# A change to a kernel

A Trainium2 kernel in raw Bass. Each change is traced through the code before it is run; then its result is given, and at the end why.

## The inputs

From the reference program:

~~~python
kernel_name = 'mk_flamingo_gated_d2_seqx_r4_d2bd43'
~~~

The reference program's inputs, by name, type and shape:

~~~text
x: float32 [128, 128, 256]
ctx_1024: float32 [128, 128, 256]
mask_BxSxS2_ik1: int32 [128, 128, 128]
g_xattn: float32 [2]
g_ffn: float32 [2]
L0_ffn_kernel: bfloat16 [256, 256]
L0_ffn_input_scale: float32 [1]
L0_ffn_kernel_scale: float32 [1]
L0_ffn_bias: bfloat16 [256]
L1_xattn_Wq: float32 [256, 256]
L1_xattn_bq: float32 [256]
L1_xattn_Wk: float32 [256, 256]
L1_xattn_bk: float32 [256]
L1_xattn_Wv: float32 [256, 256]
L1_xattn_bv: float32 [256]
L1_xattn_Wo: float32 [256, 256]
L1_xattn_bo: float32 [256]
L1_ffn_weight: float32 [256, 256]
L1_ffn_gamma: float32 [256]
L1_ffn_beta: float32 [256]
~~~

## The kernel

This version passes the check below. Parts that the changes do not touch are left out, as marked.

~~~python
from contextlib import ExitStack
import concourse.bass as bass
from concourse import mybir
FP32 = mybir.dt.float32
BF16 = mybir.dt.bfloat16
I32 = mybir.dt.int32
U32 = mybir.dt.uint32
ALU = mybir.AluOpType
ACT = mybir.ActivationFunctionType
AX = mybir.AxisListType
P = 128
D = 256
H = 16
DH = D // H
G = 4
HG = H // G
DC = D // P
VW = DH + 1
RING = 4
UNROLL = 2 * RING
EPS = 1e-5
SCALE = float(DH) ** -0.5
MASKED = -float(2 ** 100)
ROUND = 1.5 * 2.0 ** 23
# ... lines 25 to 29 left out
EXPONENT = 0x7F800000
QMAX = 127.0
THRESHOLD = 0.7
def build(nc, x, ctx, mask, g_xattn, g_ffn, f8_kernel, in_scale, kernel_scale, f8_bias,
          wq, bq, wk, bk, wv, bv, wo, bo, w_tern, gamma, beta, out):
    NB = x.shape[0]
# ... lines 36 to 39 left out
    def rows(v):
        return v.rearrange("(a n) -> a n", a=1).partition_broadcast(P)
    stack = ExitStack()
    with stack:
        def sb(name, shape, dt):
            return stack.enter_context(nc.sbuf_tensor(name, shape, dt))
        def ps(name, shape, dt):
            return stack.enter_context(nc.psum_tensor(name, shape, dt))
        def sem(name):
            return stack.enter_context(nc.semaphore(name))
        X = sb("X", [P, NB * D], FP32)
# ... lines 51 to 66 left out
        eps_col = sb("eps_col", [P, 2], FP32)
        shift4 = sb("shift4", [P, NB], FP32)
        rstd4 = sb("rstd4", [P, NB], FP32)
        absmax = sb("absmax", [P, NB], FP32)
        U = [sb(f"U{n}", [P, 4, P], FP32)[:, :, :] for n in range(RING)]
        UM = [sb(f"UM{n}", [P, 4, 2, P], FP32)[:, :, :, :] for n in range(RING)]
# ... lines 73 to 80 left out
        V = [sb(f"V{n}", [P, H, VW], FP32) for n in range(RING)]
# ... lines 82 to 90 left out
        nmax = sb("nmax", [P, H], FP32)
        rden = sb("rden", [P, H], FP32)
        attn = sb("attn", [P, D], FP32)
        ff_xy = sb("ff_xy", [P, 2, D], BF16)
# ... lines 95 to 114 left out
        q_eo = [UM[n // 2][:, n % 2 * DC:(n % 2 + 1) * DC, :, :] for n in range(RING)]
        c_x = [a_probs[n // 2][:, n % 2 * HG:(n % 2 + 1) * HG, :].rearrange("p h t -> p (h t)") for n in range(RING)]
        c_f = [UM[n // 2][:, n % 2 * DC:(n % 2 + 1) * DC, :, :] for n in range(RING)]
        c_qT = [t[:, 0:DC, :].rearrange("p c t -> p (c t)").bitcast(BF16).rearrange("p (c b t) -> p c b t", c=DC, b=2)
                for t in U]
        gb_T = sb("gb_T", [P, 2, DC], FP32)
        max_pair = ps("bank_max", [P, 2, HG, P], FP32)
        exp_pair = ps("bank_exp", [P, 2, HG, P], FP32)
        bank_max = [max_pair[:, n, :, :] for n in range(2)]
        bank_exp = [exp_pair[:, n, :, :] for n in range(2)]
# ... lines 125 to 135 left out
        CONSTS = 19
# ... lines 137 to 160 left out
        a_in_out = sem("a_in_out")
        a_masked = sem("a_masked")
        a_v_made = sem("a_v_made")
        a_max_scores = sem("a_max_scores")
# ... lines 165 to 168 left out
        a_scores = sem("a_scores")
        a_probs_made = sem("a_probs_made")
        a_attn_made = sem("a_attn_made")
        a_attn_out = sem("a_attn_out")
        a_attn_back = sem("a_attn_back")
        a_attn_normed = sem("a_attn_normed")
        a_x_added = sem("a_x_added")
        a_fx_made = sem("a_fx_made")
# ... lines 177 to 180 left out
        a_fq_Td = sem("a_fq_Td")
        a_fq_out = sem("a_fq_out")
        a_fy_made = sem("a_fy_made")
        a_y_out = sem("a_y_out")
# ... lines 185 to 229 left out
        A_LO, A_HI = -7, NB + 9
        A_ALONE = NB - 1
        AB = A_ALONE + 7
        B_ALONE = A_HI - AB
        B_LO, B_HI = -7, NB + 8
        def step_of(run, i):
            run(i, i % UNROLL, lambda off: 0 <= i + off < NB)
        def both_passes(run_a, run_b, settle=lambda: None):
            for i in range(A_LO, A_ALONE):
# ... lines 239 to 246 left out
            for i in range(B_ALONE, B_HI):
                step_of(run_b, i)
                if i < 9 or i >= NB - 8:
                    settle()
        def steps_c(run, lo, hi):
            for i in range(lo, hi):
                run(i, i % RING, lambda off: 0 <= i + off < NB // 2)
        def xs(b):
            return X[:, b * D:(b + 1) * D]
        def xs2(b):
            return X[:, b * D:(b + 2) * D]
        x_view = X[:, :].rearrange("p (b n) -> p b n", n=D)
        def col(t, b):
            return t[:, b:b + 1]
        def x_landed(b):
            return x_in[b % UNROLL], 16 * (b // UNROLL + 1)
        def ctx_landed(b, again):
            return ctx_in[b % RING], 16 * (again * NB // RING + b // RING + 1)
        def ctx_T_landed(b):
            return ctx_T_out[b % RING], 16 * (b // RING + 1)
        def upto(n):
            return min(max(n, 0), NB)
        def a_stats_by(i):
            return 2 * upto(i + 6) + 2 * upto(i - 2)
        def b_stats_by(i):
            return 2 * upto(i - 4) + 2 * upto(i + 8)
        def mask_landed(b):
            return mask_in[b % 2], 16 * (b // 2 + 1)
        @block.sync
        def _(sp):
# ... lines 277 to 288 left out
            for n, w in enumerate((wq, wk, wv, wo, w_tern)):
                sp.dma_start(X[:, (NB - 10 + 2 * n) * D:(NB - 8 + 2 * n) * D].rearrange("p (c n) -> p c n", c=DC),
                             w.rearrange("(c p) n -> p c n", p=P)).then_inc(weights_in, 16)
            def step_a(i, k, live):
# ... lines 293 to 304 left out
            def step_b(i, k, live):
                if live(4):
                    if i < 0:
                        sp.wait_ge(a_v_made, NB + i + 1)
                        sp.wait_ge(*ctx_T_landed(NB + i))
                    else:
                        sp.wait_ge(b_v_proj, i + 1)
                    sp.dma_start(a_ctx[k % RING], out_d[:, i + 4, :]).then_inc(ctx_in[k % RING], 16)
                if live(3):
                    if live(1):
                        sp.wait_ge(b_mask_made, i + 2)
                    sp.dma_start(mask_i[(k + 1) % 2], mask_d[:, i + 3, :]).then_inc(mask_in[(k + 1) % 2], 16)
# ... lines 317 to 321 left out
            sp.wait_ge(pass_end, 5)
            for i in range(NB // 2):
                sp.wait_ge(c_x_done, i + 1)
                sp.dma_start(out_d[:, 2 * i:2 * i + 2, :], x_view[:, 2 * i:2 * i + 2, :]).then_inc(stored[i % RING], 16)
            for n in range(RING):
                sp.wait_ge(stored[n], 16 * (NB // 2 // RING))
        @block.gpsimd
        def _(pool):
            own = [0]
            def mine(ins):
                own[0] += 1
                ins.then_inc(pool_own, 1)
            def settle():
                pool.wait_ge(pool_own, own[0])
# ... lines 336 to 350 left out
            def top_of_shift(k2):
                top = a_nmax[:, k2, :].rearrange("p (i b) -> p i b", i=4)
                mine(nc.gpsimd.tensor_copy(sh_v[:, :, :, 0], top))
                settle()
                return nc.gpsimd.tensor_tensor(sh_v[:, :, :, 1], top, sh_v[:, :, :, 0], ALU.subtract)
            def step_a(i, k, live):
                odd = k % 2 == 1
                if odd and (live(3) or live(-5)):
                    s = k // 2 % 2
                    lo, hi = 0 if live(-5) else 2, 4 if live(3) else 2
                    pool.wait_ge(a_stats, a_stats_by(i - 1))
                    mine(nc.gpsimd.tensor_tensor(a_var[:, lo:hi], a_stat[:, s, lo:hi, 1],
# ... lines 363 to 371 left out
                if live(1):
# ... lines 373 to 376 left out
                    nc.gpsimd.tensor_scalar(UM[s][:, :, 1, :], U[s][:, :, :], heads_eo[:, 1:2], 0.0,
                                            ALU.mult, ALU.add).then_inc(a_masked, 1)
                if live(-3):
                    pool.wait_ge(a_attn_normed, i - 2)
                    nc.gpsimd.tensor_tensor(xs(i - 3), xs(i - 3), attn[:, :], ALU.add).then_inc(a_x_added, 1)
                if live(1):
                    nc.gpsimd.tensor_scalar(V[s][:, :, 0:DH], a_ctx[s].rearrange("p (h d) -> p h d", d=DH),
                                            gate[:, 0:1], 0.0, ALU.mult, ALU.add).then_inc(a_v_made, 1)
                if live(0):
# ... lines 386 to 390 left out
            def step_b(i, k, live):
                odd = k % 2 == 1
                s = k // 2 % 2
                if odd and (live(5) or live(-7)):
                    lo, hi = 0 if live(-7) else 2, 4 if live(5) else 2
                    pool.wait_ge(b_stats, b_stats_by(i - 1))
                    mine(nc.gpsimd.tensor_tensor(a_var[:, lo:hi], a_stat[:, s, lo:hi, 1],
                                                 eps_col[:, 0:1].broadcast_to([P, hi - lo]), ALU.add))
                    nc.gpsimd.tensor_tensor(a_shift[:, s, lo:hi], zero_col[:, 0:1].broadcast_to([P, hi - lo]),
                                            a_stat[:, s, lo:hi, 0], ALU.subtract).then_inc(b_stats_got, 1)
                    settle()
                    mine(nc.gpsimd.tensor_tensor(a_rstd[:, s, lo:hi], a_var[:, lo:hi],
                                                 eps_col[:, 1:2].broadcast_to([P, hi - lo]), ALU.pow))
                    settle()
                    if live(-7):
                        mine(nc.gpsimd.tensor_tensor(rstd4[:, i - 7:i - 5], a_rstd[:, s, 0:2],
                                                     zero_col[:, 0:1].broadcast_to([P, 2]), ALU.add))
                        nc.gpsimd.tensor_tensor(shift4[:, i - 7:i - 5], a_shift[:, s, 0:2], a_rstd[:, s, 0:2],
                                                ALU.mult).then_inc(b_n2_ready, 1)
                    if live(5):
                        nc.gpsimd.tensor_tensor(a_shift[:, s, 2:4], a_shift[:, s, 2:4], a_rstd[:, s, 2:4], ALU.mult)\
                          .then_inc(b_n1_made, 1)
                if live(1):
                    if odd:
                        pool.wait_ge(b_qk_made, i + 3)
                    mine(nc.gpsimd.tensor_scalar(k_eo[(k + 1) % 2][:, :, 0, :], kT[(k + 1) % UNROLL], heads_eo[:, 0:1],
                                                 0.0, ALU.mult, ALU.add))
                    nc.gpsimd.tensor_scalar(k_eo[(k + 1) % 2][:, :, 1, :], kT[(k + 1) % UNROLL], heads_eo[:, 1:2], 0.0,
                                            ALU.mult, ALU.add).then_inc(b_masked, 1)
                if live(0):
                    for e in range(2):
                        mine(nc.gpsimd.tensor_scalar(q_eo[k % RING][:, :, e, :], qT[k % RING], heads_eo[:, e:e + 1], 0.0,
                                                     ALU.mult, ALU.add))
                    mine(nc.gpsimd.tensor_tensor(xs(i), xs(i), bo_bc[:, :], ALU.add))
                if live(-7):
                    pool.wait_ge(b_n2_made, i - 6)
                    mine(nc.gpsimd.tensor_tensor(n2[k % 2], n2[k % 2], gamma_bc[:, :], ALU.mult))
                    settle()
                    nc.gpsimd.tensor_tensor(n2[k % 2], n2[k % 2], beta_bc[:, :], ALU.add).then_inc(b_n2_scaled, 1)
                if live(0):
                    pool.wait_ge(b_max_made, i + 1)
                    top_of_shift(k % 2).then_inc(b_shift_made, 1)
# ... lines 433 to 439 left out
        def _(act):
# ... lines 441 to 443 left out
                act.wait_ge(set_w_T, n + 1)
                nc.scalar.activation(wT[n][:, :, :].rearrange("p c n -> p (c n)"), bank_t[n % 2][:, :], ACT.Copy)\
                  .then_inc(set_w_out, 1)
            act.wait_ge(set_w_T, 5)
            nc.scalar.activation(tern[:, :, :].rearrange("p c n -> p (c n)"), bank_t[0][:, :], ACT.Copy)\
              .then_inc(tern_made, 1)
            def attn_copy():
                return nc.scalar.activation(attn_T[:, :, :].rearrange("p g t -> p (g t)"), bank_o[:, :], ACT.Copy)
            def exp_of(n):
                return nc.scalar.activation(a_probs[n], exp_pair[:, :, :, :].rearrange("p i h t -> p (i h) t"), ACT.Exp,
                                            scale=SCALE)
            def normed(dst, b, s, n):
                return nc.scalar.activation(dst, xs(b), ACT.Identity, bias=a_shift[:, s, n:n + 1],
                                            scale=a_rstd[:, s, n:n + 1])
            def step_a(i, k, live):
                odd = k % 2 == 1
                if odd and live(2):
                    normed(a_xn[1], i + 2, (k // 2 + 1) % 2, 3).then_inc(a_xn_made, 1)
                if not odd and live(-5):
                    normed(ff_xy[:, 1, :], i - 5, (k + 7) // 2 % 2, 1).then_inc(a_fx_made, 1)
                if live(-2):
                    act.wait_ge(a_scores, 2 * (i - 2) + 1)
                    exp_of(1).then_inc(a_probs_made, 1)
                if live(1):
                    if live(-3):
                        act.wait_ge(*ctx_T_landed(i - 3))
                    act.wait_ge(a_in_Td, i + 2)
                    nc.scalar.activation(U[(k + 1) % RING][:, :, :].rearrange("p c t -> p (c t)"), bank_t[0][:, :],
                                         ACT.Copy).then_inc(a_in_out, 1)
                if live(-1):
                    act.wait_ge(a_shift_Td, i)
                    nc.scalar.activation(sh_T[(k + 1) % 2], bank_tb[1][:, 0:4 * P], ACT.Copy).then_inc(a_shift_out, 1)
                if odd and live(-9):
                    if live(-13):
                        act.wait_ge(a_y_used, (i - 13) // 2 + 1)
                    act.wait_ge(a_fy_made, (i - 9) // 2 + 1)
                    nc.scalar.activation(a_y[(k + 7) // 2 % 2].rearrange("p b n -> p (b n)"), bank_m[:, :],
                                         ACT.Copy, scale=scales[:, 3:4]).then_inc(a_y_out, 1)
                if live(-2):
                    act.wait_ge(a_scores, 2 * (i - 2) + 2)
                    exp_of(0).then_inc(a_probs_made, 1)
                if odd and (live(3) or live(-5)):
                    act.wait_ge(a_norm, (i + 3) // 2 + 1)
                if odd and live(-5):
                    if live(-7):
                        act.wait_ge(a_ff_scaled, (i - 7) // 2 + 1)
                    normed(ff_xy[:, 0, :], i - 5, k // 2 % 2, 0)
                if not odd and live(2):
                    normed(a_xn[0], i + 2, (k // 2 + 1) % 2, 2).then_inc(a_xn_made, 1)
                if not odd and live(-8):
                    act.wait_ge(a_fq_Td, (i - 8) // 2 + 1)
                    nc.scalar.activation(ff_qT2[:, :, :].rearrange("p c t -> p (c t)"), bank_tb[1][:, 4 * P:8 * P],
                                         ACT.Copy, scale=F8_UP).then_inc(a_fq_out, 1)
                if live(-2):
                    act.wait_ge(a_attn_made, i - 1)
                    attn_copy().then_inc(a_attn_out, 1)
            def exp_seed(ring):
                return nc.scalar.activation(exp_pair[:, :, :, :].rearrange("p i h t -> p (i h) t"),
                                            mask_T[ring].rearrange("p (o t) -> p o t", o=1).broadcast_to([P, H // 2, P]),
                                            ACT.Copy)
            def step_b(i, k, live):
                odd = k % 2 == 1
                if live(5) and not live(4):
                    act.wait_ge(b_primed, 1)
                if live(-2):
                    act.wait_ge(b_scores, 2 * (i - 2) + 1)
                    exp_of(1).then_inc(b_probs_made, 1)
                if live(-1):
                    act.wait_ge(b_shift_Td, i)
                    nc.scalar.activation(sh_mask_T[(k + 1) % 2], bank_tb[1][:, 0:5 * P], ACT.Copy)\
                      .then_inc(b_shift_out, 1)
                if live(-2):
                    act.wait_ge(b_probs_made, 2 * (i - 2) + 1)
                    exp_seed(k % 2).then_inc(b_exp_seeded, 1)
                if not odd and live(4):
                    act.wait_ge(b_n1_made, (i + 4) // 2 + 1)
                    for n in range(2):
                        normed(a_xn[n], i + 4 + n, (k // 2 + 1) % 2, 2 + n).then_inc(b_xn_made, 1)
                if live(-7):
                    if odd:
                        act.wait_ge(b_n2_ready, (i - 7) // 2 + 1)
                    if live(-9):
                        act.wait_ge(b_n2_used, i - 8)
                    nc.scalar.activation(n2[k % 2], xs(i - 7), ACT.Identity, bias=col(shift4, i - 7),
                                         scale=col(rstd4, i - 7)).then_inc(b_n2_made, 1)
                if live(1):
                    act.wait_ge(b_v_proj, i + 2)
                    nc.scalar.activation(V[(k + 1) % RING][:, :, 0:DH],
                                         bank_m[:, 0:D].rearrange("p (h d) -> p h d", d=DH), ACT.Copy)\
                      .then_inc(b_v_out, 1)
                if live(-2):
                    act.wait_ge(b_scores, 2 * (i - 2) + 2)
                    exp_of(0).then_inc(b_probs_made, 1)
                if live(-3):
                    act.wait_ge(b_cn_Td, i - 2)
                    nc.scalar.activation(cn_nT.rearrange("p c t -> p (c t)"), bank_t[1][:, D:2 * D], ACT.Copy)\
                      .then_inc(b_cn_out, 1)
                if live(-1):
                    if live(-2):
                        act.wait_ge(b_probs_made, 2 * (i - 2) + 2)
                    else:
                        act.wait_ge(b_shift_out, i)
                    exp_seed((k + 1) % 2).then_inc(b_exp_seeded, 1)
                if live(4):
                    act.wait_ge(b_in_Td, i + 5)
                    nc.scalar.activation(xn_T[:, :, k % 2, :], bank_t[0][:, 0:D].rearrange("p (c t) -> p c t", c=DC),
                                         ACT.Copy).then_inc(b_in_out, 1)
                if live(-2):
                    act.wait_ge(b_attn_made, i - 1)
                    attn_copy().then_inc(b_attn_out, 1)
            both_passes(step_a, step_b)
            act.drain().then_inc(pass_end, 1)
            act.wait_ge(pass_end, 5)
            def step_c(i, k, live):
                if live(0):
                    act.wait_ge(c_Td, i + 1)
                    for c in range(DC):
                        last = nc.scalar.activation(c_f[k][:, c, :, :],
                                                    bank_x[k].rearrange("p (b c t) -> p c b t", b=2, c=DC)[:, c],
                                                    ACT.Identity, bias=gb_T[:, 1, c:c + 1], scale=gb_T[:, 0, c:c + 1])
                    last.then_inc(c_out, 1)
                if live(3):
                    nc.scalar.activation(c_x[(k + 3) % RING][:, 0:D], xs(2 * i + 6), ACT.Identity,
                                         bias=col(shift4, 2 * i + 6), scale=col(rstd4, 2 * i + 6))\
                      .then_inc(c_normed, 1)
            steps_c(step_c, -3, NB // 2)
        @block.vector
        def _(vec):
            own = [0]
            def mine(ins):
                own[0] += 1
                ins.then_inc(vec_own, 1)
                return own[0]
            def settle(n=None):
                vec.wait_ge(vec_own, own[0] if n is None else n)
            v = nc.vector
            a_stats_done, b_stats_done = [0], [0]
            def a_stat_of(ins):
                a_stats_done[0] += 1
                ins.then_inc(a_stats, 1)
                return a_stats_done[0]
            def edge():
                settle()
                vec.wait_ge(a_stats, a_stats_done[0])
                if b_stats_done[0]:
                    vec.wait_ge(b_stats, b_stats_done[0])
            def b_stat_of(ins):
                b_stats_done[0] += 1
                ins.then_inc(b_stats, 1)
                return b_stats_done[0]
# ... lines 594 to 597 left out
            v.tensor_copy(bv_cols, bv_T[:, :].rearrange("p (c o) -> p c o", o=1).broadcast_to([P, DC, P]))\
             .then_inc(bv_made, 1)
            mine(v.reciprocal(scales[:, 2:3], scales[:, 0:1]))
            mine(v.reciprocal(inv_sk[:, :], scales[:, 1:2]))
            mine(v.tensor_tensor(scales[:, 3:4], scales[:, 0:1], scales[:, 1:2], ALU.mult))
            settle()
            mine(v.tensor_scalar(scales[:, 3:4], scales[:, 3:4], 1.0 / (F8_UP * F8_DOWN), None, ALU.mult))
            vec.wait_ge(ident_made, 2)
            eo = identf[:, :].rearrange("p (a e d) -> p a e d", e=2, d=DH)
            for e in range(2):
                mine(v.tensor_reduce(heads_eo[:, e:e + 1], eo[:, :, e, :], axis=AX.XY, op=ALU.max))
            def round_f8(dst, t, e):
                mine(v.tensor_scalar(e.bitcast(U32), t.bitcast(U32), EXPONENT, None, ALU.bitwise_and))
                settle()
                mine(v.tensor_scalar(e, e, F8_LEAST, F8_ROUND, ALU.max, ALU.mult))
                settle()
                mine(v.tensor_tensor(t, t, e, ALU.add))
                settle()
                return v.tensor_tensor(dst, t, e, ALU.subtract)
            for c in range(DC):
# ... lines 618 to 624 left out
                settle()
                mine(v.reciprocal(ff_t[:, :], ff_e[:, :]))
                mine(v.tensor_scalar(attn[:, :], attn[:, :], F8_DOWN, None, ALU.mult))
                settle()
                mine(v.scalar_tensor_tensor(f8_w[:, c, :], ff_t[:, :], 0.0, attn[:, :], ALU.mult, ALU.add))
                settle()
            vec.wait_ge(weights_in, 16 * 5)
            wt = X[:, (NB - 2) * D:NB * D]
            absw = scratch2[:, 2 * D:4 * D]
            mine(v.scalar_tensor_tensor(absw, wt, -1.0, wt, ALU.mult, ALU.max))
# ... lines 635 to 653 left out
            settle()
            mine(v.reciprocal(nmax[:, 6:7], nmax[:, 5:6]))
            settle()
            mine(v.tensor_tensor(alpha[:, :], bank_m[:, 2:3], nmax[:, 6:7], ALU.mult))
            vec.wait_ge(gates_made, 1)
            vec.wait_ge(bv_out, 1)
            mine(v.tensor_tensor(bo_bc[:, :], max_pair[:, 0, 0:2, :].rearrange("p h t -> p (h t)"), bo_bc[:, :], ALU.add))
            settle()
            mine(v.tensor_scalar(bo_bc[:, :], bo_bc[:, :], gate[:, 1:2], None, ALU.mult))
            settle()
            v.tensor_tensor(alpha[:, :], alpha[:, :], gate[:, 3:4], ALU.mult).then_inc(setup_done, 1)
            bank_oh = bank_o[:, :].rearrange("p (h c) -> p h c", h=H)
            def attn_scaled():
                return v.tensor_tensor(attn[:, :].rearrange("p (h d) -> p h d", d=DH), bank_oh[:, :, 0:DH],
                                       rden[:, :].rearrange("p (h o) -> p h o", o=1).broadcast_to([P, H, DH]),
                                       ALU.mult)
            def max_of(n, k2):
                return v.tensor_reduce(a_nmax[:, k2, n * H // 2:(n + 1) * H // 2],
                                       max_pair[:, :, :, :].rearrange("p i h t -> p (i h) t"), axis=AX.X,
                                       op=ALU.max, negate=True)
            def step_a(i, k, live):
                odd = k % 2 == 1
                s, n = (k + 1) // 2 % 2, (k + 1) % 2
                y = a_y[(k + 6) // 2 % 2]
                if live(0):
                    vec.wait_ge(a_max_scores, 2 * i + 1)
                    max_of(0, k % 2).then_inc(a_max_made, 1)
                if live(-3):
                    vec.wait_ge(a_attn_back, i - 2)
                    n_rden = mine(v.reciprocal(rden[:, :], bank_oh[:, :, DH]))
                if live(5):
                    vec.wait_ge(*x_landed(i + 5))
                    n_bn = a_stat_of(v.bn_stats(st6[:, :], xs(i + 5)))
                if live(-3):
                    settle(n_rden)
                    attn_scaled().then_inc(a_attn_normed, 1)
                if odd and (live(5) or live(-3)) and (live(1) or live(-7)) and not live(0):
                    vec.wait_ge(a_stats_got, (i + 1) // 2 + 1)
                if live(5):
                    vec.wait_ge(a_stats, n_bn)
                    a_stat_of(v.bn_aggr(a_stat[:, s, 2 + n, :], st6[:, :]))
                if odd and live(-7):
                    vec.wait_ge(a_fx_made, (i - 7) // 2 + 1)
                    v.tensor_scalar(a_t, ff_xy[:, :, :].rearrange("p b n -> p (b n)"), scales[:, 2:3],
                                    None, ALU.mult).then_inc(a_ff_scaled, 1)
                if not odd and live(-8):
                    if live(-10) and not live(0):
                        vec.wait_ge(a_fq_Td, (i - 10) // 2 + 1)
                    vec.wait_ge(a_grid_added, (i - 8) // 2 + 1)
                    v.tensor_tensor(ff_qq[:, :, :].rearrange("p b n -> p (b n)"), a_t, a_e, ALU.subtract)\
                     .then_inc(a_fq_made, 1)
                if live(0):
                    vec.wait_ge(a_max_scores, 2 * i + 2)
                    max_of(1, k % 2).then_inc(a_max_made, 1)
                if odd and live(-7):
                    vec.wait_ge(a_ff_scaled, (i - 7) // 2 + 1)
                    n_e = mine(v.tensor_scalar(a_e.bitcast(U32), a_t.bitcast(U32), EXPONENT, None, ALU.bitwise_and))
                if not odd and live(-10):
                    vec.wait_ge(a_y_out, (i - 10) // 2 + 1)
                    n_y = mine(v.tensor_tensor(y, y, f8_bias_bc[:, :].rearrange("p (b n) -> p b n", b=1)
                                               .broadcast_to([P, 2, D]), ALU.add))
                if live(-3):
                    vec.wait_ge(a_x_added, i - 2)
                    n_bn = a_stat_of(v.bn_stats(st6f[:, :], xs(i - 3)))
                if odd and live(-7):
                    settle(n_e)
                    v.tensor_scalar(a_e, a_e, F8_LEAST, F8_ROUND, ALU.max, ALU.mult).then_inc(a_grid_made, 1)
                if not odd and live(-10):
                    settle(n_y)
                    v.scalar_tensor_tensor(xs2(i - 10), y.rearrange("p b n -> p (b n)"), gate[:, 2:3],
                                           xs2(i - 10), ALU.mult, ALU.add).then_inc(a_y_used, 1)
                if live(-3):
                    vec.wait_ge(a_stats, n_bn)
                    a_stat_of(v.bn_aggr(a_stat[:, s, n, :], st6f[:, :]))
            def max_seed(ring):
                return v.tensor_copy(max_pair[:, :, :, :].rearrange("p i h t -> p (i h) t"),
                                     mask_b[ring].rearrange("p (o t) -> p o t", o=1).broadcast_to([P, H // 2, P]))
            def step_b(i, k, live):
                odd = k % 2 == 1
                s, n = (k + 1) // 2 % 2, (k + 1) % 2
                if live(5) and not live(4):
                    vec.wait_ge(b_primed, 1)
                if live(-4):
                    vec.wait_ge(b_y_made, i - 3)
                    v.scalar_tensor_tensor(xs(i - 4), bank_m[:, D:2 * D], gate[:, 1:2], xs(i - 4),
                                           ALU.mult, ALU.add).then_inc(b_y_added, 1)
                if live(-5):
                    vec.wait_ge(b_y_added, i - 4)
                    n_f = b_stat_of(v.bn_stats(st6_b[n][:, 6:12], xs(i - 5)))
                if live(7):
                    n_bn = b_stat_of(v.bn_stats(st6_b[n][:, 0:6], xs(i + 7)))
                if live(0):
                    vec.wait_ge(b_max_scores, 2 * i + 1)
                    n_max = mine(max_of(0, k % 2))
                    settle(n_max)
                    max_seed(k % RING).then_inc(b_max_seeded, 1)
                if live(-3):
                    vec.wait_ge(b_attn_back, i - 2)
                    mine(v.reciprocal(rden[:, :], bank_oh[:, :, DH]))
                    settle()
                    attn_scaled().then_inc(b_attn_normed, 1)
                if live(1):
                    vec.wait_ge(*mask_landed(i + 1))
                    v.tensor_scalar(mask_b[(k + 1) % RING], mask_i[(k + 1) % 2], 0.0, MASKED,
                                    ALU.is_equal, ALU.mult).then_inc(b_mask_made, 1)
                def biased(pair, part):
                    return v.tensor_tensor(pair.rearrange("p c b t -> p c (b t)"),
                                           bank_t[0][:, :].rearrange("p (c n) -> p c n", c=DC),
                                           bqk_T[:, part * DC:(part + 1) * DC].rearrange("p (c o) -> p c o", o=1)
                                           .broadcast_to([P, DC, 2 * P]), ALU.add)
                if odd and live(1) or not odd and live(2):
                    vec.wait_ge(b_qk_proj, i + 3)
                    (biased(k_pair[(k + 1) // 2 % RING], 1) if odd else biased(q_pair[(k + 2) // 2 % 2], 0))\
                        .then_inc(b_qk_made, 1)
                if odd and (live(7) or live(-5)) and (live(3) or live(-9)) and not live(0):
                    vec.wait_ge(b_stats_got, (i + 3) // 2 + 1)
                if live(-5):
                    vec.wait_ge(b_stats, n_f)
                    b_stat_of(v.bn_aggr(a_stat[:, s, n, :], st6_b[n][:, 6:12]))
                if live(7):
                    vec.wait_ge(b_stats, n_bn)
                    b_stat_of(v.bn_aggr(a_stat[:, s, 2 + n, :], st6_b[n][:, 0:6]))
                if live(-8):
                    vec.wait_ge(b_n2_scaled, i - 7)
                    v.tensor_reduce(col(absmax, i - 8), n2[(k + 1) % 2], axis=AX.X, op=ALU.max,
                                    apply_absolute_value=True).then_inc(b_n2_used, 1)
                if live(0):
                    vec.wait_ge(b_max_scores, 2 * i + 2)
                    max_of(1, k % 2).then_inc(b_max_made, 1)
                if live(1):
                    vec.wait_ge(b_mask_made, i + 2)
                    if live(0):
                        vec.wait_ge(b_max_made, i + 1)
                    max_seed((k + 1) % RING).then_inc(b_max_seeded, 1)
            both_passes(step_a, step_b, edge)
            vec.wait_ge(b_n2_used, NB)
            v.tensor_reduce(nmax[:, 0:1], absmax[:, :], axis=AX.X, op=ALU.max).then_inc(scale_in, 1)
            vec.wait_ge(scale_all, 1)
            mine(v.tensor_scalar(nmax[:, 2:3], nmax[:, 1:2], 1e-8, 1.0 / QMAX, ALU.max, ALU.mult))
            settle()
            mine(v.reciprocal(nmax[:, 3:4], nmax[:, 2:3]))
            mine(v.tensor_tensor(nmax[:, 4:5], nmax[:, 2:3], alpha[:, :], ALU.mult))
            settle()
# ... lines 797 to 802 left out
            def step_c(i, k, live):
                if live(0):
                    vec.wait_ge(c_out, i + 1)
                    v.tensor_scalar(c_qT[k].rearrange("p c b t -> p (c b t)"), c_f[k].rearrange("p c b t -> p (c b t)"),
                                    ROUND, ROUND, ALU.add, ALU.subtract).then_inc(c_q_made, 1)
                if live(-1):
                    vec.wait_ge(c_y_made, i)
                    v.scalar_tensor_tensor(xs2(2 * i - 2), bank_y[(k + 3) % RING],
                                           nmax[:, 4:5], xs2(2 * i - 2), ALU.mult, ALU.add).then_inc(c_x_done, 1)
                if live(3):
                    v.tensor_scalar(c_x[(k + 3) % RING][:, D:2 * D], xs(2 * i + 7), col(rstd4, 2 * i + 7),
                                    col(shift4, 2 * i + 7), ALU.mult, ALU.add).then_inc(c_normed_v, 1)
            steps_c(step_c, -3, NB // 2 + 1)
        @block.tensor
        def _(pe):
# ... lines 818 to 820 left out
            def weight_T(n):
                w = X[:, (NB - 10 + 2 * n) * D:(NB - 8 + 2 * n) * D]
                for ic in range(DC):
                    for oc in range(DC):
                        last = nc.tensor.transpose(
                            bank_t[n % 2][:, (ic * DC + oc) * P:(ic * DC + oc + 1) * P],
                            w[:, oc * D + ic * P:oc * D + (ic + 1) * P], identf[:, :])
                last.then_inc(set_w_T, 1)
            for n in range(4):
                if n >= 2:
                    pe.wait_ge(set_w_out, n - 1)
                weight_T(n)
            pe.wait_ge(tern_sum, 1)
            mm(bank_m[:, 0:1], ones, nmax[:, 0:1], start=True, stop=True).then_inc(tern_tot, 1)
            pe.wait_ge(tern_sum, 2)
            mm(bank_m[:, 1:3], ones, nmax[:, 3:5], start=True, stop=True).then_inc(tern_tot, 1)
            pe.wait_ge(set_w_out, 4)
            weight_T(4)
            pe.wait_ge(bv_made, 1)
            for c in range(DC):
                last = mm(max_pair[:, 0, 0:2, :].rearrange("p h t -> p (h t)"), bv_cols[:, c, :], woT[:, c, :],
                          start=c == 0, stop=c == DC - 1)
            last.then_inc(bv_out, 1)
            pe.wait_ge(setup_done, 1)
            def attn_transposes():
                for g in range(G):
                    last = nc.tensor.transpose(bank_o[:, g * P:(g + 1) * P], attn_T[:, g, :], identf[:, :])
                return last
            def add_shift(n, ring, start):
                for r in (2 * (1 - n), 2 * (1 - n) + 1):
                    last = mm(exp_pair[:, r % 2, :, :], ones_b[32 * r:32 * r + 32, :],
                              sh_T[ring][32 * r:32 * r + 32, :], start=start, stop=False, skip_group_check=True)
                return last
            def max_mm(r, c, now, start):
                return mm(max_pair[:, r % 2, 2 * c:2 * c + 2, :], now[0][32 * r:32 * r + 32, c, :],
                          now[1][32 * r:32 * r + 32, c, :, :], start=start, stop=True, skip_group_check=True)
            def exp_mm(r, c, before):
                return mm(exp_pair[:, r % 2, 2 * c:2 * c + 2, :], before[0][32 * r:32 * r + 32, c, :],
                          before[1][32 * r:32 * r + 32, c, :, :], start=False, stop=True, skip_group_check=True)
            def weigh(k4, n, c, j):
                r, e = 2 * n + j // 2, j % 2
                return mm(bank_o[32 * j:32 * j + VW, (2 * c + n) * P:(2 * c + n + 1) * P],
                          V[k4][:, 8 * c + 2 * r + e, :], a_probs[n][:, r % 2 * HG + 2 * c + e, :],
                          start=True, stop=True)
            def fill_a(i, n, k, live):
                now = (U[k % RING][:, 0:DC], UM[k % RING][:, DC:2 * DC])
                before = (U[(k + 2) % RING][:, DC:2 * DC], UM[(k + 2) % RING][:, 0:DC])
                lo, hi = 2 * n, 2 * (1 - n)
                if live(-2):
                    if n == 1:
                        pe.wait_ge(a_probs_made, 2 * (i - 2) + 1)
                    elif live(0):
                        pe.wait_ge(a_masked, i + 1)
                    add_shift(n, k % 2, True)
                elif live(0):
                    pe.wait_ge(a_masked, i + 1)
                for c in range(DC):
                    if live(0):
                        if c == 0 and n + 2 * i > 0:
                            pe.wait_ge(a_max_made, 2 * i + n)
                        max_mm(lo, c, now, True)
                        last = max_mm(lo + 1, c, now, True)
                        if c == DC - 1:
                            last.then_inc(a_max_scores, 1)
                    if live(-2):
                        exp_mm(hi, c, before)
                        last = exp_mm(hi + 1, c, before)
                        if c == DC - 1:
                            last.then_inc(a_scores, 1)
            def step_a(i, k, live):
                odd = k % 2 == 1
                fill_a(i, 0, k, live)
                if live(-3):
                    pe.wait_ge(a_attn_out, i - 2)
                    attn_transposes().then_inc(a_attn_back, 1)
                if live(1):
                    s = (k + 1) % RING
                    pe.wait_ge(a_xn_made, i + 2)
                    for n in range(DC):
                        nc.tensor.transpose(bank_t[0][:, n * P:(n + 1) * P], a_xn[(k + 1) % 2][:, n * P:(n + 1) * P],
                                            identf[:, :])
                    pe.wait_ge(*ctx_landed(i + 1, 0))
                    for n in range(DC):
                        last = nc.tensor.transpose(bank_t[0][:, (DC + n) * P:(DC + n + 1) * P],
                                                   a_ctx[s][:, n * P:(n + 1) * P], identf[:, :])
                    last.then_inc(a_in_Td, 1)
                if live(-1):
                    pe.wait_ge(a_shift_made, i)
                    for b in range(4):
                        last = nc.tensor.transpose(bank_tb[1][:, b * P:(b + 1) * P], sh[:, b * P:(b + 1) * P],
                                                   ident[:, :])
                    last.then_inc(a_shift_Td, 1)
                if odd and live(-9):
                    pe.wait_ge(a_fq_out, (i - 9) // 2 + 1)
                    for b in range(2):
                        for c in range(DC):
                            last = mm(bank_m[:, b * D:(b + 1) * D], ff_qT2[:, DC * b + c, :], f8_w[:, c, :],
                                      start=c == 0, stop=c == DC - 1)
                    last.then_inc(a_fy_made, 1)
                fill_a(i, 1, k, live)
                if live(-2):
                    if live(-3):
                        pe.wait_ge(a_attn_normed, i - 2)
                    if not live(0):
                        pe.wait_ge(a_v_made, i - 1)
                if live(-1) and not live(-2):
                    pe.wait_ge(a_shift_out, i)
                if live(-2):
                    for c in range(DC):
                        for j in range(HG):
                            if live(-1) and c == 0 and j == 1:
                                pe.wait_ge(a_shift_out, i)
                            weigh((k + 2) % RING, 1, c, j)
                if not odd and live(-8):
                    pe.wait_ge(a_fq_made, (i - 8) // 2 + 1)
                    for n in range(2 * DC):
                        last = nc.tensor.transpose(bank_tb[1][:, (4 + n) * P:(5 + n) * P],
                                                   ff_qq[:, n // DC, n % DC * P:(n % DC + 1) * P], ident[:, :])
                    last.then_inc(a_fq_Td, 1)
                if live(-2):
                    pe.wait_ge(a_probs_made, 2 * (i - 2) + 2)
                    for c in range(DC):
                        for j in range(HG):
                            last = weigh((k + 2) % RING, 0, c, j)
                    last.then_inc(a_attn_made, 1)
            def fill_b(i, n, k, live):
                now = (qT[k % RING], k_eo[k % 2])
                before = (kT[(k + 6) % UNROLL], q_eo[(k + 2) % RING])
                lo, hi = 2 * n, 2 * (1 - n)
                for c in range(DC):
                    if live(0):
                        if c == 0:
                            pe.wait_ge(b_max_seeded, 2 * i + n + 1)
                        max_mm(lo, c, now, False)
                        last = max_mm(lo + 1, c, now, False)
                        if c == DC - 1:
                            last.then_inc(b_max_scores, 1)
                    if live(-2):
                        if c == 0:
                            pe.wait_ge(b_exp_seeded, 2 * (i - 2) + n + 1)
                        exp_mm(hi, c, before)
                        exp_mm(hi + 1, c, before)
                if live(-2):
                    add_shift(n, k % 2, False).then_inc(b_scores, 1)
            def step_b(i, k, live):
                odd = k % 2 == 1
                if live(5) and not live(4):
                    for b in bank_max + bank_exp:
                        last = mm(b, ident[:, :], ident[:, :].rearrange("p (o t) -> p o t", o=1)
                                  .broadcast_to([P, HG, P]), start=True, stop=True, skip_group_check=True)
                    last.then_inc(b_primed, 1)
                if live(0) and not live(-3):
                    pe.wait_ge(b_masked, i + 1)
                fill_b(i, 0, k, live)
                if live(-3):
                    pe.wait_ge(b_attn_out, i - 2)
                    attn_transposes().then_inc(b_attn_back, 1)
                if live(-1):
                    pe.wait_ge(b_shift_made, i)
                    for b in range(4):
                        if odd and live(1) and b >= 2:
                            pe.wait_ge(*ctx_landed(i + b - 1, 1))
                        nc.tensor.transpose(bank_tb[1][:, b * P:(b + 1) * P], sh[:, b * P:(b + 1) * P], ident[:, :])
                    nc.tensor.transpose(bank_tb[1][:, 4 * P:5 * P], mask_b[(k + 3) % RING], ident[:, :])\
                      .then_inc(b_shift_Td, 1)
                elif odd and live(1):
                    for b in range(2, 4):
                        pe.wait_ge(*ctx_landed(i + b - 1, 1))
                if live(3):
                    pe.wait_ge(b_in_out, i + 4)
                def project_pair(w, src):
                    for n in range(DC):
                        for c in range(DC):
                            last = mm(bank_t[0][:, n * D:(n + 1) * D].rearrange("p (b t) -> p b t", b=2),
                                      w[:, c, n * P:(n + 1) * P], src(c), start=c == 0, stop=c == DC - 1)
                    last.then_inc(b_qk_proj, 1)
                if odd and live(1):
                    project_pair(wkT, lambda c: ctx_pair[(k + 1) // 2 % 2][:, :, c, :])
                elif not odd and live(2):
                    project_pair(wqT, lambda c: xn_T[:, c, :, :])
                if live(-4):
                    pe.wait_ge(b_y_added, i - 3)
                if live(1) and not live(-2) and (k + AB) % 2 == 1:
                    pe.wait_ge(a_y_out, (i + AB - 9) // 2 + 1)
                if live(1):
# ... lines 1006 to 1009 left out
                fill_b(i, 1, k, live)
                if live(-1) and not live(-2):
                    pe.wait_ge(b_shift_out, i)
                if live(-2):
                    if live(-3):
                        pe.wait_ge(b_attn_normed, i - 2)
                    for c in range(DC):
                        for j in range(HG):
                            if live(-1) and c == 0 and j == 1:
                                pe.wait_ge(b_shift_out, i)
                            if live(4) and c == 0 and j == 2:
                                pe.wait_ge(b_xn_made, i + 5)
                            weigh((k + 2) % RING, 1, c, j)
                if live(-3):
                    if not live(-2):
                        pe.wait_ge(b_attn_normed, i - 2)
                    for c in range(DC):
                        last = nc.tensor.transpose(bank_t[1][:, D + c * P:D + (c + 1) * P], attn[:, c * P:(c + 1) * P],
                                                   identf[:, :])
                    last.then_inc(b_cn_Td, 1)
                if odd and live(1) or not odd and live(2):
                    pe.wait_ge(b_qk_made, i + 3)
                if live(4):
                    if not live(-2):
                        pe.wait_ge(b_xn_made, i + 5)
                    for c in range(DC):
# ... lines 1036 to 1038 left out
                if live(-2):
                    for c in range(DC):
                        for j in range(HG):
                            if c == 0 and j == 0:
                                pe.wait_ge(b_probs_made, 2 * (i - 2) + 2)
                            if live(1) and c == 0 and j == 1:
                                pe.wait_ge(b_v_out, i + 2)
                            if live(1) and c == 0 and j == 2:
                                pe.wait_ge(b_masked, i + 2)
                            last = weigh((k + 2) % RING, 0, c, j)
                    last.then_inc(b_attn_made, 1)
                elif live(1):
                    pe.wait_ge(b_v_out, i + 2)
                if live(-3):
# ... lines 1053 to 1059 left out
            def step_c(i, k, live):
# ... lines 1061 to 1069 left out
                if live(0):
# ... lines 1071 to 1075 left out
                    last.then_inc(c_y_made, 1)
            steps_c(step_c, -2, NB // 2)
INPUTS = ['x', 'ctx_1024', 'mask_BxSxS2_ik1', 'g_xattn', 'g_ffn', 'L0_ffn_kernel', 'L0_ffn_input_scale',
          'L0_ffn_kernel_scale', 'L0_ffn_bias', 'L1_xattn_Wq', 'L1_xattn_bq', 'L1_xattn_Wk', 'L1_xattn_bk',
          'L1_xattn_Wv', 'L1_xattn_bv', 'L1_xattn_Wo', 'L1_xattn_bo', 'L1_ffn_weight', 'L1_ffn_gamma',
          'L1_ffn_beta']
def kernel(**inputs):
# ... lines 1083 to 1087 left out
    for name in INPUTS:
        a = np.ascontiguousarray(inputs[name])
        arrays[f"in_{name}"] = a
        args.append(nc.dram_tensor(f"in_{name}", a.shape, mybir.dt.from_np(a.dtype), kind="ExternalInput").ap())
    shape = arrays["in_x"].shape
    args.append(nc.dram_tensor("out_y", shape, FP32, kind="ExternalOutput").ap())
# ... lines 1094 to 1097 left out
~~~

## The check

Each version is built for the chip and then run in the instruction-level simulator with its race detector on. The run must end, and the outputs must be finite and agree with the reference within bounds. A version can fail by a data race, a semaphore race, a deadlock, NaN or inf, wrong values, a read of memory that it has not written, or a refusal by the build. The simulator fills memory that was never written with NaN and refuses most reads of bytes that still belong to an earlier tile.

## Change 1, to the kernel above

~~~diff
--- before.py
+++ after.py
@@ -464,6 +464,9 @@
                 if live(-2):
                     act.wait_ge(a_scores, 2 * (i - 2) + 1)
                     exp_of(1).then_inc(a_probs_made, 1)
+                if live(-3):
+                    act.wait_ge(a_attn_made, i - 2)
+                    attn_copy().then_inc(a_attn_out, 1)
                 if live(1):
                     if live(-3):
                         act.wait_ge(*ctx_T_landed(i - 3))
@@ -494,9 +497,6 @@
                     act.wait_ge(a_fq_Td, (i - 8) // 2 + 1)
                     nc.scalar.activation(ff_qT2[:, :, :].rearrange("p c t -> p (c t)"), bank_tb[1][:, 4 * P:8 * P],
                                          ACT.Copy, scale=F8_UP).then_inc(a_fq_out, 1)
-                if live(-2):
-                    act.wait_ge(a_attn_made, i - 1)
-                    attn_copy().then_inc(a_attn_out, 1)
             def exp_seed(ring):
                 return nc.scalar.activation(exp_pair[:, :, :, :].rearrange("p i h t -> p (i h) t"),
                                             mask_T[ring].rearrange("p (o t) -> p o t", o=1).broadcast_to([P, H // 2, P]),
@@ -678,15 +678,9 @@
                 if live(0):
                     vec.wait_ge(a_max_scores, 2 * i + 1)
                     max_of(0, k % 2).then_inc(a_max_made, 1)
-                if live(-3):
-                    vec.wait_ge(a_attn_back, i - 2)
-                    n_rden = mine(v.reciprocal(rden[:, :], bank_oh[:, :, DH]))
                 if live(5):
                     vec.wait_ge(*x_landed(i + 5))
                     n_bn = a_stat_of(v.bn_stats(st6[:, :], xs(i + 5)))
-                if live(-3):
-                    settle(n_rden)
-                    attn_scaled().then_inc(a_attn_normed, 1)
                 if odd and (live(5) or live(-3)) and (live(1) or live(-7)) and not live(0):
                     vec.wait_ge(a_stats_got, (i + 1) // 2 + 1)
                 if live(5):
@@ -702,6 +696,11 @@
                     vec.wait_ge(a_grid_added, (i - 8) // 2 + 1)
                     v.tensor_tensor(ff_qq[:, :, :].rearrange("p b n -> p (b n)"), a_t, a_e, ALU.subtract)\
                      .then_inc(a_fq_made, 1)
+                if live(-3):
+                    vec.wait_ge(a_attn_back, i - 2)
+                    mine(v.reciprocal(rden[:, :], bank_oh[:, :, DH]))
+                    settle()
+                    attn_scaled().then_inc(a_attn_normed, 1)
                 if live(0):
                     vec.wait_ge(a_max_scores, 2 * i + 2)
                     max_of(1, k % 2).then_inc(a_max_made, 1)
@@ -846,8 +845,10 @@
                 for g in range(G):
                     last = nc.tensor.transpose(bank_o[:, g * P:(g + 1) * P], attn_T[:, g, :], identf[:, :])
                 return last
-            def add_shift(n, ring, start):
+            def add_shift(n, ring, start, masked=0):
                 for r in (2 * (1 - n), 2 * (1 - n) + 1):
+                    if r == 3 and masked:
+                        pe.wait_ge(a_masked, masked)
                     last = mm(exp_pair[:, r % 2, :, :], ones_b[32 * r:32 * r + 32, :],
                               sh_T[ring][32 * r:32 * r + 32, :], start=start, stop=False, skip_group_check=True)
                 return last
@@ -869,9 +870,9 @@
                 if live(-2):
                     if n == 1:
                         pe.wait_ge(a_probs_made, 2 * (i - 2) + 1)
-                    elif live(0):
-                        pe.wait_ge(a_masked, i + 1)
-                    add_shift(n, k % 2, True)
+                    elif live(-3):
+                        pe.wait_ge(a_probs_made, 2 * (i - 3) + 2)
+                    add_shift(n, k % 2, True, i + 1 if live(0) and n == 0 else 0)
                 elif live(0):
                     pe.wait_ge(a_masked, i + 1)
                 for c in range(DC):
@@ -891,8 +892,12 @@
                 odd = k % 2 == 1
                 fill_a(i, 0, k, live)
                 if live(-3):
-                    pe.wait_ge(a_attn_out, i - 2)
-                    attn_transposes().then_inc(a_attn_back, 1)
+                    if not live(-2):
+                        pe.wait_ge(a_probs_made, 2 * (i - 3) + 2)
+                    for c in range(DC):
+                        for j in range(HG):
+                            last = weigh((k + 1) % RING, 0, c, j)
+                    last.then_inc(a_attn_made, 1)
                 if live(1):
                     s = (k + 1) % RING
                     pe.wait_ge(a_xn_made, i + 2)
@@ -901,11 +906,15 @@
                                             identf[:, :])
                     pe.wait_ge(*ctx_landed(i + 1, 0))
                     for n in range(DC):
+                        if n == 1 and odd and live(-9):
+                            pe.wait_ge(a_fq_out, (i - 9) // 2 + 1)
                         last = nc.tensor.transpose(bank_t[0][:, (DC + n) * P:(DC + n + 1) * P],
                                                    a_ctx[s][:, n * P:(n + 1) * P], identf[:, :])
                     last.then_inc(a_in_Td, 1)
                 if live(-1):
                     pe.wait_ge(a_shift_made, i)
+                    if odd and live(-9) and not live(1):
+                        pe.wait_ge(a_fq_out, (i - 9) // 2 + 1)
                     for b in range(4):
                         last = nc.tensor.transpose(bank_tb[1][:, b * P:(b + 1) * P], sh[:, b * P:(b + 1) * P],
                                                    ident[:, :])
@@ -917,6 +926,9 @@
                             last = mm(bank_m[:, b * D:(b + 1) * D], ff_qT2[:, DC * b + c, :], f8_w[:, c, :],
                                       start=c == 0, stop=c == DC - 1)
                     last.then_inc(a_fy_made, 1)
+                if live(-3):
+                    pe.wait_ge(a_attn_out, i - 2)
+                    attn_transposes().then_inc(a_attn_back, 1)
                 fill_a(i, 1, k, live)
                 if live(-2):
                     if live(-3):
@@ -937,12 +949,6 @@
                         last = nc.tensor.transpose(bank_tb[1][:, (4 + n) * P:(5 + n) * P],
                                                    ff_qq[:, n // DC, n % DC * P:(n % DC + 1) * P], ident[:, :])
                     last.then_inc(a_fq_Td, 1)
-                if live(-2):
-                    pe.wait_ge(a_probs_made, 2 * (i - 2) + 2)
-                    for c in range(DC):
-                        for j in range(HG):
-                            last = weigh((k + 2) % RING, 0, c, j)
-                    last.then_inc(a_attn_made, 1)
             def fill_b(i, n, k, live):
                 now = (qT[k % RING], k_eo[k % 2])
                 before = (kT[(k + 6) % UNROLL], q_eo[(k + 2) % RING])
@@ -965,6 +971,7 @@
             def step_b(i, k, live):
                 odd = k % 2 == 1
                 if live(5) and not live(4):
+                    pe.wait_ge(a_probs_made, 2 * NB)
                     for b in bank_max + bank_exp:
                         last = mm(b, ident[:, :], ident[:, :].rearrange("p (o t) -> p o t", o=1)
                                   .broadcast_to([P, HG, P]), start=True, stop=True, skip_group_check=True)
~~~

### Trace

1. Hunks in order.
 - ACT `step_a`: `attn_copy` (reads bank_o, writes attn_T, increments a_attn_out) moves from the end of step i for block i-2 to early in step i for block i-3.
 - DVE `step_a`: reciprocal into rden plus `attn_scaled` move past the ff_qq subtract; `n_rden` disappears.
 - PE `add_shift`: new `masked` argument, a wait on a_masked before r == 3.
 - PE `fill_a`: for n == 0, a_probs_made is awaited first.
 - PE `step_a`: `weigh(.., 0, ..)` moves to the next step, slot `(k + 1) % RING`; a_fq_out waits are added; `attn_transposes` moves after the bank_m matmuls; the old tail is removed.
 - PE `step_b`: priming waits `a_probs_made, 2 * NB`.

2. a_attn_made and a_attn_out counts. At step i=3, PE runs weigh 0 for block 0 (k=3, V[0]) and a_attn_made becomes 1. ACT waits `a_attn_made, i - 2` = 1, copies, and a_attn_out becomes 1. PE waits `a_attn_out, i - 2` = 1. At i=NB+2 all three are NB. Each stays at one per block.

3. bank_o contents. Step i writes columns of n=1 for block i-2; step i+1 writes n=0 for the same block. Does anything write bank_o between? The transposes of step i precede weigh 1, and those of step i+1 follow weigh 0 and the a_attn_out wait. Weigh 1 follows `pe.wait_ge(a_attn_normed, i - 2)`, so DVE has finished reading. ACT reads only after a_attn_made, while PE's next bank_o write waits for a_attn_out. No bank conflict is found.

4. V ring. Weigh 0 at step i reads block i-3 in V[(i+1)%4], and Pool in its step i writes V for block i+1 into that very slot. Is that write ordered behind the read? In Pool's queue `pool.wait_ge(a_attn_normed, i - 2)` stands before the V write. That value comes from DVE after a_attn_back, after a_attn_out, after a_attn_made, which rides on the last weigh 0. For i<3 the slot has no earlier reader. The wait orders it.

5. a_probs. exp_of(0) for block i-2 at ACT step i overwrites a_probs[0], read by weigh 0 of block i-3 at PE step i. It waits `a_scores, 2 * (i - 2) + 2`, incremented in `fill_a(i, 1)`, after weigh 0. The Trainium skill's page on TensorE says matmuls start and complete in program order, so the read is done. For RAW, `a_probs_made, 2 * (i - 3) + 2` precedes weigh 0 in `fill_a`; at i=NB+2, where live(-2) is false, the `if not live(-2)` branch gives 2*NB.

6. exp_pair. `add_shift(0)` at step i writes both banks with start=True, while exp_of(0) of block i-3 read them at ACT step i-1. At i=3 the wait is 2, at i=2 no earlier reader exists. n == 1 keeps 2(i-2)+1. Then the delayed a_masked: for n=0, r runs 2, 3, so the wait fires, ahead of every `max_mm`. At i=0 and 1 the `elif live(0)` waits. The order holds.

7. bank_tb[1] holds 8P bf16 = 2 KiB, one bank. ACT's `ff_qT2` copy at even step i-1 was formerly covered by a_attn_out, since attn_copy followed it. Now the odd step's shift transposes need another order. With live(1), the n == 1 context transpose waits `a_fq_out, (i - 9) // 2 + 1`; the increment at i-1 is (i-9)//2+1, equal. At i=NB-1, live(1) is false and the second wait fires before b=0. For the ff_qq transposes at even steps, a_shift_out is waited before them. Both directions are ordered.

8. bank_t[0]. The lost a_attn_out also covered the U copy. At step i+1 the transposes follow `fill_a(i+1, 0)`, which waits `a_masked, i + 2`; Pool made that UM from the U copied at ACT step i (the wait line itself is left out). Independently a_probs_made 2(i-2)+2 is incremented after that copy in ACT's FIFO. In early steps the first reason alone serves.

9. bank_m. The a_y copy of ACT step i-2 must precede PE's write at odd i. `a_fq_out` of ACT step i-1 comes later in the same strict FIFO, and PE waits for it immediately before the matmuls, in the drain as well.

10. DVE. `settle()` covers the reciprocal before `attn_scaled`. attn is rewritten only after the prior step's `a_x_added` wait, so Pool's read is finished; rden is free too. The stats order is unchanged in count. When live(0) skips a_stats_got, max_scores 2i+1 still follows a_masked i+1, Pool step i-1, later than the Pool step i-2 being waited on.

11. Deadlock, middle trip. PE step i: fill_a 0, weigh 0, input transposes, shift transposes, a_attn_out, attn transposes, fill_a 1. ACT: exp_of(1), attn_copy, U copy; its needs are earlier PE items and, for the U copy, `ctx_T_landed(i - 3)`. DVE: max_of(0), then a_attn_back, then max_of(1). PE's fill_a 1 needs a_max_made 2i+1, from max_of(0), so no cycle. Could DVE's even-step `a_grid_added` wait, now before attn_scaled, need Pool past its a_attn_normed wait of the same step? The Pool line is left out. Had it stood after Pool's same-step a_max_made wait, the old order would hang too, since a_grid_added already preceded max_of(1); the count made at odd steps fits Pool's odd step i-1, whose a_attn_normed is already given. This rests partly on unseen lines.

12. Odd step: ACT waits a_ff_scaled (i-7)//2+1 from DVE step i; DVE issues that now before a_attn_back, and attn_copy is earlier on ACT anyway. No loop.

13. Pass overlap. `both_passes` is partly left out. B step -5 pairs with A step NB+1 (AB = NB+6). Priming waits 2*NB, whose last increment is exp_of(0) at ACT step NB+1, needing `fill_a(NB+1, 1)`. If B ran first, PE would hang. Which is it? `a_y_out, (i + AB - 9) // 2 + 1` in `step_b` needs a_fy_made from the paired A step, so A must be first. ACT likewise reaches exp_of(0) before its b_primed wait. The priming therefore neither hangs nor overwrites unread scores. A step NB+2 then finishes block NB-1, and B first uses bank_o at i=2, A step NB+8.

14. Weighing. Each order formerly given by a_attn_out has a replacement. The riskiest access is weigh 0's later read of V[(k+1)%RING], closed by Pool's `a_attn_normed, i - 2` wait before the V write; next is bank_tb[1], closed by a_fq_out. The forecast is a pass, with residual doubt over left-out Pool and SP lines.

Verdict before the run: it passes the check (chance of passing: 86 in 100).

### Result

The version passed the check. It also gave the right result on a Trainium2 chip.

## Why change 1 passed

A near version failed with a data race:

~~~text
PsumBankConflict: PSUM bank conflict (core 0): PE WRITE(bank_exp) and the earlier PE WRITE(bank_exp) both use PSUM bank 2, partitions 0-31, and nothing orders them: the earlier instruction is PE instruction #83 and engine PE is only synchronized with PE instructions through #74. PSUM collision: two Tensor Engine matmuls from different row tiles (stationary operands at SBUF partitions 0 and 64, tiling mode 32x128) write the same PSUM bank quadrant (partitions 0-127 and 0-127) without ordering. The PE array runs different row tiles of one tiling mode concurrently; on trn2 this is NRT error 1004 (PSUM_COLLISION) at 4 or more fp32 columns per matmul and silently wrong sums at 1-2 columns.
[cut]
~~~

From that version to this one (the hunks that bear on the fault; 4 others are left out):

~~~diff
--- before.py
+++ after.py
@@ -869,7 +871,7 @@
                     if n == 1:
                         pe.wait_ge(a_probs_made, 2 * (i - 2) + 1)
-                    elif live(0):
-                        pe.wait_ge(a_masked, i + 1)
-                    add_shift(n, k % 2, True)
+                    elif live(-3):
+                        pe.wait_ge(a_probs_made, 2 * (i - 3) + 2)
+                    add_shift(n, k % 2, True, i + 1 if live(0) and n == 0 else 0)
                 elif live(0):
                     pe.wait_ge(a_masked, i + 1)
@@ -891,5 +893,6 @@
                 fill_a(i, 0, k, live)
                 if live(-3):
-                    pe.wait_ge(a_probs_made, 2 * (i - 3) + 2)
+                    if not live(-2):
+                        pe.wait_ge(a_probs_made, 2 * (i - 3) + 2)
                     for c in range(DC):
                         for j in range(HG):
~~~

The easiest place to break was `add_shift` in `fill_a`. For n=0 it runs r=2 and 3, so r=2 writes half 0 of `exp_pair` from stationary rows at partition 64. The previous step's `fill_a(i-1, 1)` wrote that half with r=0, rows at partition 0.

The rule comes from the message and the PSUM page: matmuls from different row tiles of one tiling mode may not write one bank quadrant unordered. PE queue order alone is not enough.

In the old kernel `pe.wait_ge(a_probs_made, 2 * (i - 2) + 2)`, before the n=0 `weigh` ending each step, supplied the order. The change moves that `weigh` into the next step. The near version moved its wait too, placing it after `fill_a(i, 0, ...)`, and only awaited `a_masked` before `add_shift`.

The message's row partitions 0 and 64 fit this. Likely pair: `exp_mm(0, 1, ...)` of step 2 against the r=2 `add_shift` of step 3. Counting printed matmuls and transposes from 1 makes the former #83 and the last shift transpose of step 2 #74.

The passing version waits `a_probs_made, 2 * (i - 3) + 2` first, which is 2 at i=3. ACT's second exp for block 0 follows `a_scores` 2, raised by the last `exp_mm` of step 2.

The trace in hindsight. The forecast was right. 

Step 6 decided it: it quoted the right wait with the right value, 2 at i=3. It justified that wait only by ACT's read of `exp_pair`, and did not see that r=0 and r=2 are different row tiles writing one bank. Step 14 named `weigh`'s read of V as the riskiest access; the near version broke at the exp bank.

Step 11 guessed where Pool raises `a_grid_added`. Steps 4, 8, 10 and 13 also lean on left-out lines: Pool's `step_a` and `both_passes`. The result settles the hang doubts of steps 11 and 13 for this build. No second fault was named.

To carry over. When matmuls move across a step boundary, list the waits that move with them, and check whether one ordered two PE writes from different row tiles into one PSUM bank, not only a PE write against a reader.
